# A change to a kernel

A Trainium2 kernel in raw Bass. Each change is traced through the code before it is run; then its result is given, and at the end why.

## The inputs

From the reference program:

~~~python
kernel_name = 'mk_decoder_preln_d1_seqx_r8_14fb7f'
~~~

The reference program's inputs, by name, type and shape:

~~~text
x: float32 [8, 128, 256]
ctx_2048: float32 [8, 128, 256]
mask_Bx1x2048_fk1: float32 [8, 1, 256]
L0_attn_w_qkv: float32 [768, 256]
L0_attn_w_out: float32 [256, 256]
L0_attn_w_c1: float32 [64, 256]
L0_attn_w_c2: float32 [1, 64]
L0_xattn_Wq: float32 [128, 128]
L0_xattn_bq: float32 [128]
L0_xattn_Wk: float32 [128, 128]
L0_xattn_bk: float32 [128]
L0_xattn_Wv: float32 [128, 128]
L0_xattn_bv: float32 [128]
L0_ffn_expert_bias: float32 [8]
L0_ffn_gate_w: float32 [8, 256]
L0_ffn_w1: float32 [8, 128, 256]
L0_ffn_w2: float32 [8, 256, 128]
L0_ffn_w3: float32 [8, 128, 256]
L0_ffn_sw1: float32 [128, 256]
L0_ffn_sw2: float32 [256, 128]
L0_ffn_sw3: float32 [128, 256]
~~~

## The kernel

This version passes the check below. Parts that the changes do not touch are left out, as marked.

~~~python
from contextlib import ExitStack
import concourse.bass as bass
from concourse import mybir
import numpy as np
F32 = mybir.dt.float32
BF16 = mybir.dt.bfloat16
ALU = mybir.AluOpType
ACT = mybir.ActivationFunctionType
AX = mybir.AxisListType
P = 128
B, D = 8, 256
PAIRS = B // 2
H = 16
HD1, HD2 = D // H, P // H
E = 8
KT = D // P
# ... lines 17 to 26 left out
HALF, U = P // 2, H // 2
ONES_BF16 = float(np.full(2, 0x3F80, np.uint16).view(np.float32)[0])
MASK_ROWS = 12
MASK_SLOTS = (6, 7)
# ... lines 31 to 54 stand in the diff
def wait(engine, sem, count):
    if count > 0:
        engine.wait_ge(sem, count)
def out_bank(j):
    return MISC if j else 1
# ... lines 60 to 66 stand in the diff
    def start(self, turn):
        self.base, self.n = turn * self.links, 0
# ... lines 69 to 74 left out
def decoder(nc, x, ctx_in, mask, wqkv, wout, wq, wk, wv, bq, bk, bv, ebias, gate, w13, w2,
            cos, sin, keep_qk, keep_kq, ident, lower, out):
    with ExitStack() as stack:
# ... lines 78 to 81 left out
        ps = stack.enter_context(nc.psum_tensor("ps", [P, 8, 512], F32))
# ... lines 83 to 94 left out
        id_f = sb("id_f", [P, P])
# ... lines 96 to 99 left out
        xr = sb("xr", [P, 3, 2, D])
# ... lines 101 to 134 left out
        mT2 = sb("mT2", [P, 2, D], BF16)
# ... lines 136 to 147 left out
        gates = sb("gates", [P, 2, E])
        gT = sb("gT", [E, D])
# ... lines 150 to 157 left out
        hT = sb("hT", [P, 2, D])
        keep_f = o1[:, 0].rearrange("p (n s) -> p n s", n=2)
        d_gates = nc.dram_tensor("d_gates", [E, D], F32).ap()
        d_mrow = nc.dram_tensor("d_mrow", [2, PAIRS, 2, 2, HD2, 2, D], BF16).ap()
# ... lines 162 to 230 left out
        max2_done = sem("max2_done")
        mp2_chain = sem("mp2_chain")
        mparts2_ready = sem("mparts2_ready")
        mT2_ps = sem("mT2_ps")
        mT2_sb = sem("mT2_sb")
        mrow2_ld = [sem(f"mrow2_ld{a}") for a in range(2)]
        scores_b2 = sem("scores_b2")
        exp2 = sem("exp2")
        values2 = sem("values2")
        o2_sb = sem("o2_sb")
        placed2 = sem("placed2")
        x2_chain = sem("x2_chain")
# ... lines 243 to 247 left out
        logits = sem("logits")
        ez_ready = sem("ez_ready")
# ... lines 250 to 252 left out
        gT_sb = sem("gT_sb")
        g_st = sem("g_st")
        g_ld = [sem(f"g_ld{q}") for q in range(E // 2)]
        up = sem("up")
        u_ready = sem("u_ready")
        th_ready = sem("th_ready")
        wu_ready = sem("wu_ready")
        h_ready = sem("h_ready")
        down = sem("down")
# ... lines 262 to 264 left out
        def x2_read(turn):
            return 3 * turn + 2
# ... lines 267 to 275 left out
        def _(sp):
# ... lines 277 to 304 left out
            def cross_mask_rows(i):
                for n in range(2):
                    for s in range(2):
                        rows = d_mrow[n, i, s].rearrange("j d a t -> (j d) (a t)").rearrange("r (o n) -> r o n", o=1)
                        sp.dma_start(stack2[i % 2][n][MASK_SLOTS[s]::STEP2].rearrange("r u a t -> r u (a t)"),
                                     rows.broadcast_to([2 * HD2, U, 2 * D])).then_inc(mask2_ld[i % 2], 16)
            def cross_max(i, a):
                sp.wait_ge(mT2_sb, 2 * i + a + 1)
                for half in range(2):
                    first = HALF * half + MAX_ROW2
                    sp.dma_start(stack2[i % 2][0][first:first + 2 * STEP2 + 1:STEP2, :, a, :],
                                 mT2[HALF * half:HALF * half + 3 * U, a, :]).then_inc(mrow2_ld[a], 16)
            def store(i):
                sp.wait_ge(x3_ready, i + 1)
                sp.dma_start(out[2 * i:2 * i + 2].rearrange("a s d -> s a d"), xr[:, i % 3]).then_inc(out_st, 16)
            def store_batch(turn, a):
                sp.wait_ge(x3_ready, turn + 1)
                sp.dma_start(out[2 * (PAIRS - 1) + a], xr[:, (PAIRS - 1) % 3, a, :]).then_inc(out_st, 16)
            def gates_store(turn, batches=BOTH):
                cols = columns(batches)
                sp.wait_ge(gT_sb, turn + 1)
                sp.dma_start(d_gates[:, cols], gT[:, cols]).then_inc(g_st, 16)
            def gates_load(turn, batches=BOTH):
                cols = columns(batches)
                sp.wait_ge(g_st, 16 * (turn + 1))
                for q in range(E // 2):
                    rows = d_gates[2 * q:2 * q + 2, cols].rearrange("(o e) t -> o e t", o=1)
                    sp.dma_start(g_bc[:, 2 * q:2 * q + 2, cols],
                                 rows.broadcast_to([P, 2, cols.stop - cols.start])).then_inc(g_ld[q], 16)
            def mask_rows_store():
                sp.wait_ge(mrow_chain, 11)
                for n, rows in enumerate((mrow_q, mrow_k)):
                    for a in range(2):
                        for j in range(2):
                            for s in range(2):
                                sp.dma_start(d_mrow[n, :, s, j, :, a, :],
                                             rows[PAIRS * a:PAIRS * (a + 1), HD2 * s:HD2 * (s + 1), :]).then_inc(mrow_st, 16)
            def body(i, has_experts, has_self, has_next):
# ... lines 343 to 376 left out
            sp.dma_start(id_f[:], ident).then_inc(ld_ident, 16)
            for n in range(3):
                cols = slice(D * n, D * (n + 1))
# ... lines 380 to 404 left out
            self_max(1)
            body(0, False, True, True)
# ... lines 407 to 415 stand in the diff
            store_batch(TURN1, 1)
            sp.wait_ge(out_st, 16 * (PAIRS + 1))
        @block.tensor
        def _(pe):
            def self_turn(j):
                pe.wait_ge(xn1_ready, j + 1)
                wait(pe, rope_read, 2 * min(j, 2))
                wait(pe, o2_sb, 2 * (j - 2))
# ... lines 424 to 428 left out
            def self_project(j, n):
# ... lines 430 to 438 left out
                else:
                    pe.wait_ge(x2_chain, x2_read(2 * (j - 3) + 1))
# ... lines 441 to 455 left out
            def self_max_scores(j, c):
# ... lines 457 to 461 left out
                elif c == 1:
# ... lines 463 to 466 left out
                    else:
                        pe.wait_ge(mT2_sb, 2 * (j - 1))
                else:
                    pe.wait_ge(max1_done, 8 * j + c - 1)
                bank = ps[:, SELF_BANKS[c % 2], :]
                pe.matmul(bank, id_b[:], keep_sb[:, 0].rearrange("p g s -> p (g s)"), start=True, stop=False,
                          skip_group_check=True)
                for n in range(4):
                    cols = slice(P * a, P * (a + 1))
# ... lines 476 to 479 left out
            def self_turn_max(j):
                pe.wait_ge(mparts1_ready, j + 1)
                mT = ps[:, MISC, :].bitcast(BF16)
# ... lines 483 to 485 left out
            def self_exp_scores(j, c, banks):
# ... lines 487 to 492 left out
                bank = ps[:, banks[c % len(banks)], :]
                pe.matmul(bank, id_b[:], keep_sb[:, 1].rearrange("p g s -> p (g s)"), start=True, stop=False,
                          skip_group_check=True)
                for n in range(4):
                    cols = slice(P * a, P * (a + 1))
# ... lines 498 to 512 left out
            def self_place(j, a):
# ... lines 514 to 520 left out
                else:
                    pe.wait_ge(x2_chain, x2_read(2 * (j - 2) + 1))
# ... lines 523 to 554 left out
            def cross_max_scores(i, a, u, pair):
# ... lines 556 to 561 left out
                        pe.wait_ge(exp1, 8)
                        pe.wait_ge(x1_ready, 1)
# ... lines 564 to 579 stand in the diff
                        rows = slice(HALF * half, HALF * (half + 1))
                        mm = pe.matmul(ps[:, PAIR_BANKS[pair] + half, D * t:D * (t + 1)],
                                       stack2[p][0][rows, u, a, P * t:P * (t + 1)],
                                       stack2[p][1][rows, u, a, :], start=True, stop=True)
# ... lines 584 to 590 stand in the diff
            def cross_exp_scores(i, a, u, pair):
# ... lines 592 to 598 stand in the diff
                elif u < 5 and u != 1:
                    pe.wait_ge(max2_done, 16 * i + (13, 14, 16)[u - 2])
                elif u > 4:
                    pe.wait_ge(exp2, 16 * i + u - 1)
                for t in range(2):
                    for half in range(2):
                        rows = slice(HALF * half, HALF * (half + 1))
                        mm = pe.matmul(ps[:, PAIR_BANKS[pair] + half, D * t:D * (t + 1)],
                                       stack2[p][1][rows, u, a, P * t:P * (t + 1)],
                                       stack2[p][0][rows, u, a, :], start=True, stop=True)
                mm.then_inc(scores_b2, 1)
            def cross_values(i, a, g, t):
                if t == 0:
                    pe.wait_ge(exp2, 16 * i + U * a + 2 * g + 2)
                    if g == 0:
                        pe.wait_ge(v2_ready, i + 1)
                        if a == 1:
# ... lines 616 to 623 stand in the diff
                    first = 32 * h - HD2 * (g % 2)
                    mm = pe.matmul(ps[32 * n:32 * n + 32, PV, D * (g // 2):D * (g // 2 + 1)],
                                   windows[:, first:first + 32], prob[:, h % 8, D * t:D * (t + 1)],
                                   start=(g % 2 == 0 and t == 0), stop=(g % 2 == 1 and t == 1), skip_group_check=True)
                if t == 1:
                    mm.then_inc(values2, 1)
            def cross_place(i, a):
                pe.wait_ge(o2_sb, 2 * i + a + 1)
                if a == 1 and i < PAIRS - 1:
# ... lines 633 to 638 stand in the diff
                    pe.wait_ge(u_ready, 9 * i)
                for q in range(2):
                    for g in range(2):
                        mm = pe.matmul(ps[HALF * g:HALF * (g + 1), place_bank(i, a), D * q:D * (q + 1)],
# ... lines 643 to 654 stand in the diff
                    pe.wait_ge(exp2, 16 * PAIRS)
# ... lines 656 to 666 stand in the diff
                for a in rows:
                    for k in range(KT):
                        mm = pe.matmul(ps[:, bank.logits, E * a:E * (a + 1)], xn3T[:, k, P * a:P * (a + 1)],
                                       gate_sb[:, k, :], start=(k == 0), stop=(k == KT - 1))
                mm.then_inc(logits, 1)
            def expert_up(i, n, batches=BOTH):
                e, u, cols = ORDER[n], 9 * i + n, columns(batches)
                if n > 1:
# ... lines 675 to 708 stand in the diff
            def body(i, has_experts, has_self, has_next):
                j, s, f = i + 1, i + 2, i - 1
# ... lines 711 to 776 left out
                for u in range(U + 2):
                    if u < U:
                        cross_exp_scores(i, 1, u, u % 2)
                    if has_next and u < 8:
                        self_max_scores(s, u)
                    if u >= 2:
# ... lines 783 to 790 stand in the diff
            self_turn(0)
            for n in range(2):
# ... lines 793 to 819 left out
            self_turn_max(1)
            body(0, False, True, True)
# ... lines 822 to 843 stand in the diff
            for k in range(E + 2):
                if k + 2 <= E:
                    expert_up(TURN1, k + 2, SECOND)
                if k > 0:
                    expert_down(TURN1, k - 1, SECOND)
        @block.scalar
        def _(act):
            def self_tokens(j):
                act.wait_ge(xT1_ps, j + 1)
                wait(act, up, 9 * (j - 3))
                act.copy(xn1T[:].rearrange("p k s -> p (k s)"), ps[:, UP0, :]).then_inc(xT1_sb, 1)
            def self_values_copy(j):
                act.wait_ge(v1_proj, j + 1)
                wait(act, values1, 8 * (j - 1))
# ... lines 858 to 861 left out
            def self_high(j):
                act.wait_ge(rope_done, 2 * j + 2)
                wait(act, stack1_ld, N_STACK1 * j)
                act.copy(parts1[:, 0], qk1[:]).then_inc(high1, 1)
            def self_mid(j):
                act.wait_ge(rest1_ready, j + 1)
                act.copy(parts1[:, 1], qk1[:]).then_inc(mid1, 1)
            def self_turn_max(j):
                act.wait_ge(mT1_ps, j + 1)
                act.copy(mT1[:], ps[0:3 * H, MISC, :].bitcast(BF16)[:, 0:D]).then_inc(mT1_sb, 1)
            def self_exponential(j, c, banks):
                act.wait_ge(scores_b1, 8 * j + c + 1)
                wait(act, values1, 8 * j + c - 1)
                act.activation(prob1[:, c % 2, :], ps[:, banks[c % len(banks)], :], ACT.Exp,
                               scale=float(HD1) ** -0.5).then_inc(exp1, 1)
            def self_out(j, a):
                act.wait_ge(values1, 8 * j + 4 * a + 4)
                wait(act, placed1, 2 * (j - 1) + a + 1)
                act.copy(o1[:, :, P * a:P * (a + 1)], ps[:, DOWN, :].rearrange("p (g s) -> p g s", g=4)
                         ).then_inc(o1_sb, 1)
# ... lines 882 to 888 stand in the diff
                if n % 2 == 0:
                    wait(act, values2, 8 * i + n // 2 - 1)
                bank = PAIR_BANKS[pair]
                act.activation(prob[:, 2 * (u % 4):2 * (u % 4) + 2, :], ps[:, bank:bank + 2, :], ACT.Exp).then_inc(exp2, 1)
            def cross_out(i, a):
                act.wait_ge(values2, 8 * i + 4 * a + 4)
                wait(act, placed2, 2 * i + a)
                act.copy(o2[:].rearrange("p g s -> p (g s)"), ps[:, PV, :]).then_inc(o2_sb, 1)
            def cross_high(c, n):
# ... lines 898 to 902 left out
                act.copy(parts2[:, 0], qk2[:]).then_inc(high2[n], 1)
            def cross_mid(c, n):
                act.wait_ge(rest2_ready[n], c + 1)
                act.copy(parts2[:, 1], qk2[:]).then_inc(mid2[n], 1)
            def experts_tokens(i, batches=BOTH):
# ... lines 908 to 930 stand in the diff
                    cross_out(f, 1)
                for c in range(8):
                    if has_self:
                        self_exponential(j, c, (MISC,))
                    if has_next and c == 0:
# ... lines 936 to 1008 left out
            self_turn_max(1)
            body(0, False, True, True)
# ... lines 1011 to 1024 stand in the diff
                    experts_gates(TURN1, SECOND)
            for n in range(E + 1):
                tanh_up(TURN1, n, SECOND)
        @block.gpsimd
        def _(pool):
            nc.gpsimd.memset(minus_half[:], -0.5).then_inc(small_fills, 1)
            def inverse_deviation(which, turn):
                pool.wait_ge(var_ready[which], turn + 1)
                nc.gpsimd.tensor_tensor(rstd[:], var_eps[:], minus_half[:], ALU.pow).then_inc(rstd_ready[which], 1)
# ... lines 1034 to 1039 left out
            def cross_mask_values(c):
                pool.wait_ge(v2t_ready, c + 1)
                wait(pool, values2, 8 * c)
                for n in range(4):
                    keep = m_col[:, c % 3, n // 2, n % 2:n % 2 + 1].rearrange("p (o u) -> p o u", o=1)
                    ins = nc.gpsimd.tensor_tensor(v2[:, n, :, 0:HD2], v2t[:, n, :].rearrange("p (h d) -> p h d", h=H),
                                                  keep.broadcast_to([P, H, HD2]), ALU.mult)
                ins.then_inc(v2_ready, 1)
            def cross_mask_scale(c):
                pool.wait_ge(mbc_ld[c % 3], 48 * (c // 3 + 1))
                wait(pool, qk2_done[0], c)
                nc.gpsimd.tensor_scalar(m_bcs[:], m_bc[:, c % 3], float(HD2) ** -0.5, None, ALU.mult
                                        ).then_inc(mbcs_ready, 1)
# ... lines 1053 to 1060 stand in the diff
                pool.wait_ge(high1, j + 1)
                pool.wait_ge(rope_done, 2 * j + 2)
# ... lines 1063 to 1074 left out
            def body(i, has_experts, has_self, has_next):
                j, s, f = i + 1, i + 2, i - 1
                cross_mask_values(i)
                if has_self:
                    cross_mask_scale(j)
                if has_experts:
                    inverse_deviation(2, f)
                if has_next:
                    self_sine(s)
                    self_rest(s)
                    self_low(s)
                for k in range(E + 1):
                    if has_experts:
                        expert_product(f, k)
                    if has_self and k == 2:
                        cross_rest(j, 1)
                    if has_self and k == 3:
                        cross_low(j, 1)
                    if has_self and k == 4:
                        inverse_deviation(1, j)
                    if has_self and k == 7:
                        cross_rest(j, 0)
                    if has_self and k == 8:
# ... lines 1098 to 1105 stand in the diff
            nc.gpsimd.memset(v1[:], 1.0).then_inc(fills1, 1)
            nc.gpsimd.memset(mparts1[:], 0.0).then_inc(fills1, 1)
# ... lines 1108 to 1117 left out
            nc.gpsimd.tensor_copy(own1[:].rearrange("p q (n d) -> p q n d", n=4),
                                  id_f[:].rearrange("p (n q d) -> p q n d", n=4, q=2)).then_inc(owns, 1)
            for q in range(2):
                nc.gpsimd.tensor_copy(own2[:, q].rearrange("p (j n d) -> p j n d", j=2, n=4),
                                      id_f[:].rearrange("p (n q j d) -> p q j n d", n=4, q=2, j=2)[:, q]).then_inc(owns, 1)
# ... lines 1123 to 1132 left out
            inverse_deviation(1, 0)
            cross_rest(0, 0)
            cross_low(0, 0)
            inverse_deviation(0, 2)
            body(0, False, True, True)
# ... lines 1138 to 1144 stand in the diff
                    inverse_deviation(2, TURN1)
            for n in range(E + 1):
                expert_product(TURN1, n, SECOND)
        @block.vector
        def _(dve):
            v = nc.vector
            ln = [Chain(dve, s, 2) for s in (ln1_chain, ln2_chain, ln3_chain)]
            def layer_norm(which, turn, src, xn, ready, batches=BOTH):
# ... lines 1153 to 1162 left out
                dve.wait_ge(rstd_ready[which], turn + 1)
# ... lines 1164 to 1169 left out
            def mask_rows():
# ... lines 1171 to 1189 left out
                for c in range(3):
                    src = mrow_q[:, c:c + 1, :]
# ... lines 1192 to 1203 left out
            def self_norm(j):
                dve.wait_ge(x_ld[j % 2], 16 * (j // 2 + 1))
                wait(dve, xT1_ps, j)
                wait(dve, q2_proj, j - 1)
                wait(dve, xT3_ps, j - 3)
# ... lines 1209 to 1231 left out
            def self_normalise(j, a):
                cols = slice(P * a, P * (a + 1))
                own = ps[:, (SEL, MISC)[a], :].rearrange("p (q c s) -> p q c s", q=2, c=KT)
                dve.wait_ge(placed1, 2 * j + a + 1)
                wait(dve, attn_ready, 2 * j + a)
                v.reciprocal(o1s[:], own[:, 1]).then_inc(o1_inverse, 1)
                dve.wait_ge(o1_inverse, 2 * j + a + 1)
                v.tensor_tensor(attnT[:, :, cols], own[:, 0], o1s[:], ALU.mult).then_inc(attn_ready, 1)
            def self_residual(j):
                dve.wait_ge(oproj, j + 1)
                wait(dve, out_st, 16 * (j - 2))
# ... lines 1243 to 1245 left out
            def cross_norm(c):
                dve.wait_ge(x1_ready, c + 1)
                dve.wait_ge(xT1_ps, min(c + 2, PAIRS))
                wait(dve, xT3_ps, c - 1)
                layer_norm(1, c, xr[:, c % 3], xn2, xn2_ready)
            def cross_key_bias(c):
                dve.wait_ge(k2_proj, c + 1)
                dve.wait_ge(mbc_ld[c % 3], 48 * (c // 3 + 1))
                wait(dve, parts2_ready[0], c)
# ... lines 1255 to 1266 left out
            def cross_value_bias(c):
                dve.wait_ge(v2_proj, c + 1)
                wait(dve, v2_ready, c)
# ... lines 1270 to 1272 left out
            def cross_max(i, a, u, pair):
                bank = PAIR_BANKS[pair]
                dve.wait_ge(scores_a2, 16 * i + U * a + u + 1)
                v.tensor_reduce(max2[:, a].rearrange("p t (j u) -> p j t u", j=2)[:, :, :, u],
                                ps[:, bank:bank + 2, :].rearrange("p j (t s) -> p j t s", t=2), AX.X, ALU.max
                                ).then_inc(max2_done, 1)
            def cross_max_parts(i, a):
                dve.wait_ge(max2_done, 16 * i + U * (a + 1))
                if i == 0 and a == 0:
                    dve.wait_ge(fills2, 3)
                parts = mparts2[:, a].rearrange("p t (j r) -> p (t j) r", j=2)
                max_parts(mp2, 2 * i + a, max2[:, a].rearrange("p t (j u) -> p (t j) u", j=2),
                          mrest2[:, a].rearrange("p t (j u) -> p (t j) u", j=2),
                          [parts[:, :, U * c:U * (c + 1)] for c in range(3)], mparts2_ready)
            def cross_out(i, a):
                x2c.start(2 * i + a)
                bank = place_bank(i, a)
                dve.wait_ge(placed2, 2 * i + a + 1)
                x2c.link(v.reciprocal(o2s[:], ps[:, bank, D:2 * D]))
                wait(dve, x2_ready, 2 * i + a)
                x2c.link(v.tensor_tensor(o2d[:], ps[:, bank, 0:D], o2s[:], ALU.mult))
                x2c.link(v.tensor_tensor(o2d[:], o2d[:], m_bc[:, i % 3, a, :], ALU.mult))
                v.tensor_tensor(xr[:, i % 3, a, :], xr[:, i % 3, a, :], o2d[:], ALU.add).then_inc(x2_ready, 1)
                x2c.end()
            route = Chain(dve, route_chain, 7)
            def experts_norm(i, batches=BOTH):
                p = (PAIRS - 1 if batches == SECOND else i) % 3
                dve.wait_ge(x2_ready, 2 * PAIRS if batches == SECOND else 2 * i + batches.stop)
                if batches == BOTH:
                    dve.wait_ge(xT1_ps, min(i + 4, PAIRS))
                layer_norm(2, i, xr[:, p], xn3, xn3_ready, batches)
# ... lines 1304 to 1313 stand in the diff
                    dve.wait_ge(g_ld[ORDER[n] // 2], 16 * (i + 1))
                    gate_row = g_bc[:, ORDER[n]:ORDER[n] + 1, cols]
                    ins = v.tensor_tensor(u13[:, n % 2, :, cols], src,
                                          gate_row.broadcast_to([P, 2, cols.stop - cols.start]), ALU.mult)
                ins.then_inc(u_ready, 1)
            def hidden(i, n, batches=BOTH):
# ... lines 1320 to 1327 stand in the diff
                b, nb = batches, batches.stop - batches.start
                dve.wait_ge(ez_ready, i + 1)
# ... lines 1330 to 1346 left out
                v.scalar_tensor_tensor(gates[:, b], rank[:, b], 2.0, score[:, b], ALU.is_lt, ALU.mult
                                       ).then_inc(gates_ready, 1)
                route.end()
# ... lines 1350 to 1356 stand in the diff
                j, s, f = i + 1, i + 2, i - 1
                if i == 0:
# ... lines 1359 to 1401 left out
                for kind, u, pair in JOBS:
                    if kind == "max":
                        cross_max(i, 1, u, pair)
                cross_max_parts(i, 1)
                if s + 1 < PAIRS:
                    self_norm(s + 1)
                if has_next:
# ... lines 1409 to 1417 stand in the diff
            dve.wait_ge(ld_keep, 32)
            v.tensor_copy(id_b[:], id_f[:]).then_inc(consts, 1)
# ... lines 1420 to 1448 left out
            self_norm(2)
            body(0, False, True, True)
# ... lines 1451 to 1469 stand in the diff
    inv = 1.0 / 10000.0 ** (np.arange(0, HD1, 2, dtype=np.float32) / HD1)
    angle = np.outer(inv, np.arange(P, dtype=np.float32)).astype(np.float32)
    sign = np.where(np.arange(HD1) % 2 == 0, -1.0, 1.0)[:, None]
    cos = np.repeat(np.tile(np.cos(angle), (2, 1)), U, axis=0).astype(np.float32)
# ... lines 1474 to 1477 left out
    return cos, sin, keep, np.ascontiguousarray(keep.T), np.eye(P, dtype=np.float32), lower
def kernel(**inputs):
# ... lines 1480 to 1485 left out
    rows = np.concatenate([own, D + own, 2 * D + np.arange(D)])
# ... lines 1487 to 1511 left out
~~~

## The check

Each version is built for the chip and then run in the instruction-level simulator with its race detector on. The run must end, and the outputs must be finite and agree with the reference within bounds. A version can fail by a data race, a semaphore race, a deadlock, NaN or inf, wrong values, a read of memory that it has not written, or a refusal by the build. The simulator fills memory that was never written with NaN and refuses most reads of bytes that still belong to an earlier tile.

## Change 1, to the kernel above

~~~diff
--- before.py
+++ after.py
@@ -31,24 +31,28 @@
 MAX_ROW2 = STEP2 * (MASK_ROWS - HD2) + MASK_SLOTS[1]
 UP0, UP1, MISC, DOWN = 4, 5, 6, 7
 PV, SEL = UP0, UP1
-KEY_BANK, VALUE_BANK, TURN_BANK = 2, 3, 0
+KEY_BANK, VALUE_BANK = 2, 3
 BOTH, FIRST, SECOND = slice(0, 2), slice(0, 1), slice(1, 2)
 TURN0, TURN1 = PAIRS - 1, PAIRS
 def columns(batches):
     return slice(P * batches.start, P * batches.stop)
 class Banks:
-    def __init__(self, up, logits, gates, down):
-        self.up, self.logits, self.gates, self.down = up, logits, gates, down
-def banks_of(batches):
+    def __init__(self, turn, up, logits, gates, down):
+        self.turn, self.up, self.logits, self.gates, self.down = turn, up, logits, gates, down
+def banks_of(i, batches):
     if batches == FIRST:
-        return Banks((MISC, DOWN), DOWN, SEL, SEL)
+        return Banks(3, (MISC, SEL), 3, 3, 2)
     if batches == SECOND:
-        return Banks((1, 3), 2, 2, PV)
-    return Banks((UP0, UP1), UP0, DOWN, DOWN)
+        return Banks(1, (1, 3), 1, PV, PV)
+    if i == PAIRS - 2:
+        return Banks(MISC, (MISC, SEL), MISC, DOWN, DOWN)
+    return Banks(UP0, (UP0, UP1), UP0, DOWN, DOWN)
 PAIR_BANKS = (0, 2, MISC)
 SELF_BANKS = (DOWN, MISC)
 JOBS = (("exp", 0, 0), ("max", 4, 1), ("exp", 1, 2), ("max", 5, 0), ("exp", 2, 1), ("max", 6, 2), ("exp", 3, 0),
         ("max", 7, 1), ("exp", 4, 1), ("exp", 5, 0), ("exp", 6, 1), ("exp", 7, 0))
+EARLY = ((0,), (1,), (2,), (3,), (), (), (), (4,), (5,), (6, 7))
+LAST_EXP = ((), (), (), (), (), (), (0,), (1, 2), (3, 4), (5,))
 LEAD = ((0, 1), (2,), (3,), (), (4,), (5,), (6,), (), (7,))
 LATE = ((), (), (), (0, 1), (), (2, 3), (4,), (5,), (6, 7))
 ORDER = (E,) + tuple(range(E))
@@ -60,7 +64,11 @@
 def query_bank(c):
     return MISC if c else KEY_BANK
 def place_bank(i, a):
-    return 0 if (i, a) == (PAIRS - 1, 1) else SEL
+    return (2, 0)[a] if i == PAIRS - 1 else SEL
+def turn_bank(i, a):
+    if i == PAIRS - 1:
+        return (MISC, 3)[a]
+    return (0, MISC)[a]
 class Chain:
     def __init__(self, engine, sem, links):
         self.engine, self.sem, self.links = engine, sem, links
@@ -407,9 +415,13 @@
             for i in range(1, PAIRS - 2):
                 body(i, True, True, True)
             body(PAIRS - 2, True, True, False)
-            body(PAIRS - 1, True, False, False)
+            cross_max(PAIRS - 1, 0)
+            gates_store(PAIRS - 2)
+            gates_load(PAIRS - 2)
+            cross_max(PAIRS - 1, 1)
             gates_store(TURN0, FIRST)
             gates_load(TURN0, FIRST)
+            store(PAIRS - 2)
             gates_store(TURN1, SECOND)
             gates_load(TURN1, SECOND)
             store_batch(TURN0, 0)
@@ -564,16 +576,23 @@
                 if a == 0 and u == 1 and i == 0:
                     pe.wait_ge(qk2_done[0], 1)
                     pe.wait_ge(v2t_ready, 1)
-                if a == 1 and u == 0:
+                if a == 1 and u == 0 and i < PAIRS - 1:
                     pe.wait_ge(mT2_sb, 2 * i + 1)
                 if a == 1 and u == 1 and i + 1 < PAIRS:
                     pe.wait_ge(qk2_done[1], i + 2)
                     pe.wait_ge(v2t_ready, i + 2)
-                if a == 0 and u < 2:
+                if i == PAIRS - 1:
+                    if a == 0 and u == 0:
+                        pe.wait_ge(mT2_sb, 2 * i)
+                    elif a == 1 and u == 0:
+                        pe.wait_ge(exp2, 16 * i)
+                    else:
+                        pe.wait_ge(max2_done, 16 * i + U * a + u)
+                elif a == 0 and u < 2:
                     wait(pe, exp2, 16 * i - 1 + u if i else 0)
                 elif a == 0 or u < 5:
                     pe.wait_ge(max2_done, 16 * i + U * a + u - 1 + (a and u == 4))
-                if a == 1 and u > 4:
+                if a == 1 and u > 4 and i < PAIRS - 1:
                     pe.wait_ge(exp2, 16 * i + u - 4)
                 for t in range(2):
                     for half in range(2):
@@ -584,7 +603,7 @@
                 mm.then_inc(scores_a2, 1)
             def cross_turn_max(i, a):
                 pe.wait_ge(mparts2_ready, 2 * i + a + 1)
-                mT = ps[:, (TURN_BANK, MISC)[a], :].bitcast(BF16)
+                mT = ps[:, turn_bank(i, a), :].bitcast(BF16)
                 for t in range(2):
                     mm = pe.transpose(mT[:, P * t:P * (t + 1)], mparts2[:, a, t], id_b[:])
                 mm.then_inc(mT2_ps, 1)
@@ -592,7 +611,9 @@
                 p = i % 2
                 if u == 0:
                     pe.wait_ge(mrow2_ld[a], 32 * (i + 1))
-                if a == 1:
+                if i == PAIRS - 1:
+                    pe.wait_ge(exp2, 16 * i + U * a + u - (a == 0 and u == 0))
+                elif a == 1:
                     pe.wait_ge(exp2, 16 * i + U + max(u - 1, 0))
                 elif u == 0:
                     pe.wait_ge(max2_done, 16 * i + 11)
@@ -616,8 +637,10 @@
                             pe.wait_ge(o2_sb, 2 * i + 1)
                         elif i == 0:
                             pe.wait_ge(rope_read, 6)
+                        elif i < PAIRS - 1:
+                            pe.wait_ge(u_ready, 9 * i)
                         else:
-                            pe.wait_ge(u_ready, 9 * i)
+                            pe.wait_ge(o2_sb, 2 * i)
                 windows = v2[:, 2 * a + t].rearrange("p h c -> p (h c)")
                 for n in range(4):
                     h = 4 * g + n
@@ -633,6 +656,8 @@
                     pe.wait_ge(x2_chain, x2_read(2 * i))
                 elif a == 1:
                     pe.wait_ge(exp2, 16 * PAIRS)
+                elif i == PAIRS - 1:
+                    pe.wait_ge(mparts2_ready, 2 * PAIRS)
                 elif i == 0:
                     pe.wait_ge(attn_ready, 3)
                 else:
@@ -643,12 +668,14 @@
                                        own2[:, q], o2[:, g, :], start=True, stop=True)
                 mm.then_inc(placed2, 1)
             def experts_turn(i, batches=BOTH):
-                bank, rows = banks_of(batches), range(batches.start, batches.stop)
+                bank, rows = banks_of(i, batches), range(batches.start, batches.stop)
                 if batches == BOTH:
                     if i + 3 < PAIRS:
                         pe.wait_ge(rope_read, 2 * (i + 4))
+                    elif i + 2 < PAIRS:
+                        pe.wait_ge(o2_sb, 2 * i + 2)
                     else:
-                        pe.wait_ge(o2_sb, 2 * i + 2)
+                        pe.wait_ge(mT2_sb, 2 * PAIRS - 1)
                 elif batches == FIRST:
                     pe.wait_ge(mT2_sb, 2 * PAIRS)
                 else:
@@ -656,11 +683,11 @@
                 pe.wait_ge(xn3_ready, i + 1)
                 for k in range(KT):
                     for a in rows:
-                        mm = pe.transpose(ps[:, bank.up[0], D * k + P * a:D * k + P * (a + 1)],
+                        mm = pe.transpose(ps[:, bank.turn, D * k + P * a:D * k + P * (a + 1)],
                                           xn3[:, a, P * k:P * (k + 1)], id_f[:])
                 mm.then_inc(xT3_ps, 1)
             def experts_score(i, batches=BOTH):
-                bank, rows = banks_of(batches), range(batches.start, batches.stop)
+                bank, rows = banks_of(i, batches), range(batches.start, batches.stop)
                 pe.wait_ge(xT3_sb, i + 1)
                 if i == 0:
                     pe.wait_ge(ld_gate, 16 * 3)
@@ -675,34 +702,35 @@
                     pe.wait_ge(u_ready, u - 1)
                 if u == 0:
                     pe.wait_ge(ld_experts, 16 * 6)
-                if n == 0 and batches == BOTH:
+                if n == 0:
                     pe.wait_ge(ez_ready, i + 1)
+                    wait(pe, u_ready, 9 * i)
                 if n == 1 and batches == BOTH:
                     if i + 2 < PAIRS:
                         pe.wait_ge(attn_ready, 2 * (i + 2) + 1)
                     else:
                         pe.wait_ge(x2_chain, x2_read(2 * i + 1))
-                if n == 1 and batches == FIRST:
-                    pe.wait_ge(ez_ready, i + 1)
+                if n == 1 and batches == SECOND:
+                    pe.wait_ge(gT_sb, TURN0 + 1)
                 for w in range(2):
                     for k in range(KT):
-                        mm = pe.matmul(ps[:, banks_of(batches).up[n % 2], D * w + cols.start:D * w + cols.stop],
+                        mm = pe.matmul(ps[:, banks_of(i, batches).up[n % 2], D * w + cols.start:D * w + cols.stop],
                                        w13_sb[:, e, k, w, :], xn3T[:, k, cols], start=(k == 0), stop=(k == KT - 1))
                 mm.then_inc(up, 1)
             def experts_gates(i, batches=BOTH):
                 pe.wait_ge(gates_ready, i + 1)
-                if batches == FIRST:
-                    pe.wait_ge(x2_chain, x2_read(2 * i))
                 for a in range(batches.start, batches.stop):
-                    mm = pe.transpose(ps[0:E, banks_of(batches).gates, D + P * a:D + P * (a + 1)], gates[:, a, :], id_f[:])
+                    mm = pe.transpose(ps[0:E, banks_of(i, batches).gates, D + P * a:D + P * (a + 1)], gates[:, a, :], id_f[:])
                 mm.then_inc(g_ps, 1)
             def expert_down(i, n, batches=BOTH):
                 e = ORDER[n]
                 pe.wait_ge(h_ready, 9 * i + n + 1)
                 if n == 0:
                     pe.wait_ge(gT_sb, i + 1)
+                if n == 0 and batches == FIRST:
+                    pe.wait_ge(x2_chain, x2_read(2 * i))
                 for a in range(batches.start, batches.stop):
-                    mm = pe.matmul(ps[:, banks_of(batches).down, D * a:D * (a + 1)], hT[:, n % 2, P * a:P * (a + 1)],
+                    mm = pe.matmul(ps[:, banks_of(i, batches).down, D * a:D * (a + 1)], hT[:, n % 2, P * a:P * (a + 1)],
                                    w2_sb[:, e, :], start=(n == 0 and a == batches.start), stop=(n == E),
                                    skip_group_check=True)
                 mm.then_inc(down, 1)
@@ -783,8 +811,9 @@
                         cross_values(i, 1, (u - 2) // 2, u % 2)
                     if u == 2:
                         cross_place(i, 0)
-                    if i == PAIRS - 1 and u == U:
-                        experts_turn(TURN0, FIRST)
+                    if has_self and not has_next:
+                        for n in EARLY[u]:
+                            cross_max_scores(j, 0, n, 2)
                 if has_next:
                     self_turn_max(s)
             pe.wait_ge(ld_ident, 16)
@@ -822,22 +851,69 @@
             for i in range(1, PAIRS - 2):
                 body(i, True, True, True)
             body(PAIRS - 2, True, True, False)
-            body(PAIRS - 1, True, False, False)
-            experts_score(TURN0, FIRST)
+            last = PAIRS - 1
+            cross_place(last - 1, 1)
+            cross_max_scores(last, 1, 0, 1)
+            cross_turn_max(last, 0)
+            cross_exp_scores(last, 0, 0, 0)
+            cross_max_scores(last, 1, 1, 1)
+            cross_exp_scores(last, 0, 1, 0)
+            experts_turn(last - 1)
+            cross_exp_scores(last, 0, 2, 0)
+            for t in range(2):
+                cross_values(last, 0, 0, t)
+            experts_score(last - 1)
+            cross_max_scores(last, 1, 2, 1)
+            cross_exp_scores(last, 0, 3, 0)
+            expert_up(last - 1, 0)
+            experts_gates(last - 1)
+            expert_up(last - 1, 1)
+            for k in range(E + 2):
+                if k + 2 <= E:
+                    expert_up(last - 1, k + 2)
+                if k < 4:
+                    cross_exp_scores(last, 0, k + 4, 0)
+                if k in (0, 2, 4):
+                    for t in range(2):
+                        cross_values(last, 0, k // 2 + 1, t)
+                if k < 5:
+                    cross_max_scores(last, 1, k + 3, 1)
+                if k == 5:
+                    cross_place(last, 0)
+                    cross_turn_max(last, 1)
+                if k > 0:
+                    expert_down(last - 1, k - 1)
+                for u in LAST_EXP[k]:
+                    cross_exp_scores(last, 1, u, 0)
+                    if u in (2, 4):
+                        for t in range(2):
+                            cross_values(last, 1, u // 2 - 1, t)
+                if k == 7:
+                    experts_turn(TURN0, FIRST)
+                if k == 8:
+                    experts_score(TURN0, FIRST)
             expert_up(TURN0, 0, FIRST)
-            cross_place(PAIRS - 1, 1)
+            cross_exp_scores(last, 1, 6, 0)
+            for t in range(2):
+                cross_values(last, 1, 2, t)
             expert_up(TURN0, 1, FIRST)
             experts_gates(TURN0, FIRST)
+            cross_exp_scores(last, 1, 7, 0)
             for k in range(E + 2):
                 if k + 2 <= E:
                     expert_up(TURN0, k + 2, FIRST)
+                if k == 0:
+                    for t in range(2):
+                        cross_values(last, 1, 3, t)
                 if k > 0:
                     expert_down(TURN0, k - 1, FIRST)
-                if k == 3:
+                if k == 1:
+                    cross_place(last, 1)
+                if k == 4:
                     experts_turn(TURN1, SECOND)
-                if k == 4:
+                if k == 5:
                     experts_score(TURN1, SECOND)
-                if k == 7:
+                if k == 8:
                     experts_gates(TURN1, SECOND)
             for n in range(2):
                 expert_up(TURN1, n, SECOND)
@@ -882,7 +958,7 @@
             def turn_max(i, a):
                 act.wait_ge(mT2_ps, 2 * i + a + 1)
                 wait(act, mrow2_ld[a], 32 * i)
-                act.copy(mT2[:, a, :], ps[:, (TURN_BANK, MISC)[a], :].bitcast(BF16)[:, 0:D]).then_inc(mT2_sb, 1)
+                act.copy(mT2[:, a, :], ps[:, turn_bank(i, a), :].bitcast(BF16)[:, 0:D]).then_inc(mT2_sb, 1)
             def exponential(i, a, u, pair):
                 n = U * a + u
                 act.wait_ge(scores_b2, 16 * i + n + 1)
@@ -908,23 +984,22 @@
                 cols = columns(batches)
                 act.wait_ge(xT3_ps, i + 1)
                 act.copy(xn3T[:, :, cols],
-                         ps[:, banks_of(batches).up[0], :].rearrange("p (k s) -> p k s", k=KT)[:, :, cols]
+                         ps[:, banks_of(i, batches).turn, :].rearrange("p (k s) -> p k s", k=KT)[:, :, cols]
                          ).then_inc(xT3_sb, 1)
             def experts_logits(i, batches=BOTH):
                 act.wait_ge(logits, i + 1)
                 act.activation(ez[:, batches, :].rearrange("p a e -> p (a e)"),
-                               ps[:, banks_of(batches).logits, E * batches.start:E * batches.stop], ACT.Exp, scale=-1.0
+                               ps[:, banks_of(i, batches).logits, E * batches.start:E * batches.stop], ACT.Exp, scale=-1.0
                                ).then_inc(ez_ready, 1)
             def tanh_up(i, n, batches=BOTH):
                 cols = columns(batches)
                 act.wait_ge(u_ready, 9 * i + n + 1)
-                if n >= 2 or batches == SECOND:
-                    act.wait_ge(h_ready, 9 * i + n - 1)
+                wait(act, h_ready, 9 * i + max(n - 1, 0))
                 act.activation(tanh_u[:, n % 2, cols], u13[:, n % 2, 0, cols], ACT.Tanh, scale=0.5).then_inc(th_ready, 1)
             def experts_gates(i, batches=BOTH):
                 cols = columns(batches)
                 act.wait_ge(g_ps, i + 1)
-                act.copy(gT[:, cols], ps[0:E, banks_of(batches).gates, D + cols.start:D + cols.stop]).then_inc(gT_sb, 1)
+                act.copy(gT[:, cols], ps[0:E, banks_of(i, batches).gates, D + cols.start:D + cols.stop]).then_inc(gT_sb, 1)
             def body(i, has_experts, has_self, has_next):
                 j, s, f = i + 1, i + 2, i - 1
                 if has_experts:
@@ -1011,14 +1086,38 @@
             for i in range(1, PAIRS - 2):
                 body(i, True, True, True)
             body(PAIRS - 2, True, True, False)
-            body(PAIRS - 1, True, False, False)
-            experts_tokens(TURN0, FIRST)
+            last = PAIRS - 1
+            cross_out(last - 1, 1)
+            turn_max(last, 0)
+            exponential(last, 0, 0, 0)
+            exponential(last, 0, 1, 0)
+            experts_tokens(last - 1)
+            exponential(last, 0, 2, 0)
+            experts_logits(last - 1)
+            exponential(last, 0, 3, 0)
+            experts_gates(last - 1)
+            for k in range(E + 1):
+                tanh_up(last - 1, k)
+                if k < 4:
+                    exponential(last, 0, k + 4, 0)
+                if k == 4:
+                    cross_out(last, 0)
+                if k == 5:
+                    turn_max(last, 1)
+                if k == 8:
+                    experts_tokens(TURN0, FIRST)
+                for u in LAST_EXP[k]:
+                    exponential(last, 1, u, 0)
             experts_logits(TURN0, FIRST)
-            cross_out(PAIRS - 1, 1)
+            exponential(last, 1, 5, 0)
+            exponential(last, 1, 6, 0)
             experts_gates(TURN0, FIRST)
+            exponential(last, 1, 7, 0)
             for n in range(E + 1):
                 tanh_up(TURN0, n, FIRST)
-                if n == 3:
+                if n == 0:
+                    cross_out(last, 1)
+                if n == 4:
                     experts_tokens(TURN1, SECOND)
                     experts_logits(TURN1, SECOND)
                 if n == 7:
@@ -1053,8 +1152,7 @@
             def expert_product(i, n, batches=BOTH):
                 u, cols = 9 * i + n, columns(batches)
                 pool.wait_ge(u_ready, u + 1)
-                if n >= 2 or batches == SECOND:
-                    pool.wait_ge(h_ready, u - 1)
+                wait(pool, h_ready, 9 * i + max(n - 1, 0))
                 nc.gpsimd.tensor_tensor(u_times_u3[:, n % 2, cols], u13[:, n % 2, 0, cols], u13[:, n % 2, 1, cols], ALU.mult
                                         ).then_inc(wu_ready, 1)
             def self_rest(j):
@@ -1098,8 +1196,6 @@
                         cross_low(j, 0)
                 if s + 1 < PAIRS:
                     inverse_deviation(0, s + 1)
-                if i == PAIRS - 1:
-                    inverse_deviation(2, TURN0)
             pool.wait_ge(small_fills, 1)
             inverse_deviation(0, 0)
             pool.wait_ge(xn1_ready, 1)
@@ -1138,7 +1234,12 @@
             for i in range(1, PAIRS - 2):
                 body(i, True, True, True)
             body(PAIRS - 2, True, True, False)
-            body(PAIRS - 1, True, False, False)
+            cross_mask_values(PAIRS - 1)
+            inverse_deviation(2, PAIRS - 2)
+            for n in range(E + 1):
+                expert_product(PAIRS - 2, n)
+                if n == 7:
+                    inverse_deviation(2, TURN0)
             for n in range(E + 1):
                 expert_product(TURN0, n, FIRST)
                 if n == 1:
@@ -1304,10 +1405,9 @@
             def read_up(i, n, batches=BOTH):
                 cols = columns(batches)
                 dve.wait_ge(up, 9 * i + n + 1)
-                if n >= 2 or batches == SECOND:
-                    dve.wait_ge(th_ready, 9 * i + n - 1)
-                    dve.wait_ge(wu_ready, 9 * i + n - 1)
-                src = ps[:, banks_of(batches).up[n % 2], :].rearrange("p (w t) -> p w t", w=2)[:, :, cols]
+                wait(dve, th_ready, 9 * i + max(n - 1, 0))
+                wait(dve, wu_ready, 9 * i + max(n - 1, 0))
+                src = ps[:, banks_of(i, batches).up[n % 2], :].rearrange("p (w t) -> p w t", w=2)[:, :, cols]
                 if ORDER[n] == E:
                     ins = v.tensor_copy(u13[:, n % 2, :, cols], src)
                 else:
@@ -1320,8 +1420,7 @@
                 cols = columns(batches)
                 dve.wait_ge(th_ready, 9 * i + n + 1)
                 dve.wait_ge(wu_ready, 9 * i + n + 1)
-                if n >= 2 or batches == SECOND:
-                    dve.wait_ge(down, 9 * i + n - 1)
+                wait(dve, down, 9 * i + max(n - 1, 0))
                 v.scalar_tensor_tensor(hT[:, n % 2, cols], tanh_u[:, n % 2, cols], 1.0, u_times_u3[:, n % 2, cols],
                                        ALU.add, ALU.mult).then_inc(h_ready, 1)
             def experts_route(i, batches=BOTH):
@@ -1350,7 +1449,7 @@
             def experts_finish(i, batches=BOTH):
                 p = (PAIRS - 1 if batches == SECOND else i) % 3
                 dve.wait_ge(down, 9 * (i + 1))
-                v.scalar_tensor_tensor(xr[:, p, batches], ps[:, banks_of(batches).down, :]
+                v.scalar_tensor_tensor(xr[:, p, batches], ps[:, banks_of(i, batches).down, :]
                                        .rearrange("p (a d) -> p a d", a=2)[:, batches], 0.5,
                                        xr[:, p, batches], ALU.mult, ALU.add).then_inc(x3_ready, 1)
             def body(i, has_experts, has_self, has_next):
@@ -1409,9 +1508,14 @@
                     for c in range(8):
                         self_max(s, c)
                     self_max_parts(s)
+                if has_self and not has_next:
+                    for u in range(4):
+                        cross_max(j, 0, u, 2)
                 cross_out(i, 0)
-                if i == PAIRS - 1:
-                    experts_norm(TURN0, FIRST)
+                if has_self and not has_next:
+                    for u in range(4, U):
+                        cross_max(j, 0, u, 2)
+                    cross_max_parts(j, 0)
             dve.wait_ge(small_fills, 1)
             self_norm(0)
             dve.wait_ge(ld_ident, 16)
@@ -1451,19 +1555,39 @@
             for i in range(1, PAIRS - 2):
                 body(i, True, True, True)
             body(PAIRS - 2, True, True, False)
-            body(PAIRS - 1, True, False, False)
+            last = PAIRS - 1
+            cross_out(last - 1, 1)
+            cross_max(last, 1, 0, 1)
+            experts_norm(last - 1)
+            for u in (1, 2):
+                cross_max(last, 1, u, 1)
+            experts_route(last - 1)
+            read_up(last - 1, 0)
+            for k in range(E + 1):
+                if k < E:
+                    read_up(last - 1, k + 1)
+                hidden(last - 1, k)
+                if k < 5:
+                    cross_max(last, 1, k + 3, 1)
+                if k == 4:
+                    cross_max_parts(last, 1)
+                if k == 5:
+                    cross_out(last, 0)
+                if k == 6:
+                    experts_norm(TURN0, FIRST)
             experts_route(TURN0, FIRST)
+            experts_finish(last - 1)
             for turn, batches in ((TURN0, FIRST), (TURN1, SECOND)):
                 read_up(turn, 0, batches)
-                if batches == FIRST:
-                    cross_out(PAIRS - 1, 1)
                 for k in range(E + 1):
                     if k < E:
                         read_up(turn, k + 1, batches)
                     hidden(turn, k, batches)
-                    if k == 1 and batches == FIRST:
+                    if k == 0 and batches == FIRST:
+                        cross_out(PAIRS - 1, 1)
+                    if k == 2 and batches == FIRST:
                         experts_norm(TURN1, SECOND)
-                    if k == 5 and batches == FIRST:
+                    if k == 6 and batches == FIRST:
                         experts_route(TURN1, SECOND)
                 experts_finish(turn, batches)
 def _tables():
~~~

### Trace

1. Hunks, in order.
 - Bank tables: `Banks` gains `turn`. Turn 2 (BOTH) uses turn 6, up (6,5), logits 6, gates 7, down 7. TURN0 (turn 3) uses 3, (6,5), 3, 3, 2. TURN1 (turn 4) uses 1, (1,3), 1, 4, 4. `EARLY` and `LAST_EXP` are new.
 - `place_bank(3,a)` is 2 or 0; `turn_bank(3,a)` is 6 or 3.
 - SP: `body(3)` is replaced by explicit mask-max, gate and store calls.
 - PE: waits of `cross_max_scores`, `cross_exp_scores`, `cross_values`, `cross_place`, the expert functions; EARLY scores in body 2; an unrolled tail.
 - ACT, Pool, DVE: matching tails; slot waits become `9*i+max(n-1,0)`.

2. EARLY in body 2. `cross_max_scores(3,0,u,2)` writes banks 6 and 7. At u=0 it waits `mT2_sb >= 6`, which is the copy of `turn_max(2,1)` out of bank 6. That copy follows `mparts2_ready` 6, so the DVE reads of the (2,1) maxima are over, bank 7's pair-2 ones included. For u>0 the wait is `max2_done >= 48+u`, the reduction of u-1, which suits one pair of banks. Does `experts_finish(1)` still read bank 7? Its place in the DVE body, and the stack-load waits in lines 556 to 561, are left out; nothing printed contradicts the order.

3. Can EARLY stop DVE? DVE does maxima 0..3, then `cross_out(2,0)` needing `placed2 >= 5`, then 4..7. PE scores 0..2, with `cross_place(2,0)` just before score 2, and 3; score 4 at u=7 wants 52, met by maximum 3. Score 5 wants 53, after `cross_out`, whose place is already issued. No circle.
 Is `mparts2[:, 0]` overwritten under the transpose of (2,0)? DVE has waited on later matmul increments, and the Trainium skill's TensorE page states that matmuls start and complete in program order; a transpose is a matmul there.

4. Tail start. `cross_max_scores(3,1,0,1)` waits `exp2 >= 48`, so both pairs are drained of turn 2. `cross_turn_max(3,0)` into bank 6 waits `mparts2_ready >= 7`, after all (3,0) maxima. `cross_exp_scores(3,0,0)` waits 47, the exponential of u=6 in pair 0; each later one waits `48+8a+u`, the previous exponential. Score (3,1,u) waits `56+u`, the previous maximum.
 `experts_turn(2)` writes bank 6 after `mT2_sb >= 7`, the ACT copy from bank 6. Logits in 6 follow `xT3_sb`; `expert_up(2,0)` in 6 follows `ez_ready >= 3`. `expert_up(2,1)` in 5 waits `x2_read(5)` = 17, both reads of bank 5 by `cross_out(2,1)`. Values (3,0) reach bank 4 after `o2_sb >= 6`, the copy of (2,1); turn 2 no longer uses bank 4.
 `gates(2)` writes bank 7, whose last readers were the (3,0) maxima, over before `mparts2_ready` 7. `expert_down(2,0)` follows `gT_sb >= 3`.

5. Run the turn-2 loop. k=0: up 2 wants `u_ready` 19 (`read_up(2,0)`, before the DVE loop); exp score 4 wants 52, the exponential of 3, ahead of `tanh_up(2,0)` on ACT; max 3 wants 59, maximum 2, before `experts_route`.
 k=1: up 3 wants 20, `read_up(2,1)`, needing gates from SP. SP has only `cross_max(3,0)` ahead, already released. Max 4 wants 60, maximum 3 in DVE's k=0.
 k=4: values g=3 want `exp2` 56, issued by ACT at its k=3; max 7 wants 63.
 k=5: place (3,0) wants `o2_sb` 7 (ACT k=4) and `mparts2_ready` 8 (DVE k=4). Bank 2 is free then, and bank 3 for `turn_max(3,1)`. DVE's k=5 `cross_out(3,0)` is fed by this place.
 k=6: exp score (3,1,0) wants `mrow2_ld[1]` 128; SP passes gates of turn 2 and sees `mT2_sb` 8 from ACT k=5.

6. Does `experts_norm(TURN0)` at DVE k=6 deadlock on Pool? Pool makes `inverse_deviation(2,3)` after product 7, needing `u_ready` 26 and `h_ready` 24. DVE has issued `read_up(2,7)` (26) and `hidden(2,5)` (24) earlier. Closed.
 PE k=7: scores 1, 2 want 57, 58; values (3,1,0) want 58, and ACT k=6 and k=7 supply these. `experts_turn(TURN0)` into bank 3 wants `mT2_sb` 8, the copy from bank 3. ACT k=8 `experts_tokens` overwrites `xn3T` after `xT3_ps` 4, behind `expert_up(2,8)` in PE order.
 k=8: scores 3, 4 want 59, 60, values g=1 want 60, logits follow `xT3_sb` 4. k=9: score 5 wants 61. ACT then runs logits, exponentials 5 and 6, gates, 7, the order in which PE supplies them.

7. Between turns. `expert_up(3,0)` wants `u_ready` 27, so bank 6 has been read by `read_up(2,8)`. Slot 0 of `u13`, `tanh_u` and `hT` passes from n=8 to n=0: the new thresholds give 27 for `th_ready`, `wu_ready`, `h_ready` and `down`, exactly the completion of (2,8). For n=1, slot 1's last user is n=7, count 26, covered by 27.
 Is `gT` overwritten while turn 2 stores it? Turn 3's copy follows `gates_ready` 4, which follows DVE's waits on `g_ld` 48, hence `g_st`.

8. TURN0 loop. `expert_down(3,0)` into bank 2 waits `x2_read(6)` = 20, both DVE reads of bank 2. `cross_place(3,1)` in bank 0 waits `exp2 >= 64`. DVE's k=0 `cross_out(3,1)` needs it; PE's k=1 first needs `u_ready` 29 and `h_ready` 28, both earlier on DVE.
 `experts_turn(TURN1)` at k=4 uses bank 1, after all exponentials; `xn3_ready` 5 comes from DVE k=2, with Pool's deviation at n=1. ACT's n=4 tokens wait on PE k=4, whose `down(3,3)` needs `th_ready` 31, already given. Logits at PE k=5 need `u_ready` 33 and `h_ready` 32, both reachable with tanh 4 done.
 Gates at PE k=8 need `down(3,7)`, hence tanh 7, which ACT issues before waiting `g_ps` 5. Their bank 4 was read by `cross_out(3,1)`, enforced by `o2_sb >= 8` in the place.
 TURN1 up 1 in bank 3 waits `gT_sb` 4, the last read there; up 0 in bank 1 waits `ez_ready` 5.

9. SP and counters. `x3_ready` rises 3, 4, 5 for turns 2, 3, 4, since DVE calls `experts_finish(2)` before TURN0's loop. `store(2)` after TURN0's gates wants 3, which needs only `down` 27. `out_st` reaches 80 with five stores. `g_st` and `g_ld` are each waited at full multiples before the next use.

10. Weighing. No fault appears on printed lines. The riskiest new access is the EARLY write of banks 6 and 7 during body 2, closed by `pe.wait_ge(mT2_sb, 2 * i)` and the `max2_done` ladder. What remains open is hidden body code: whether the stack of turn 3 can be ready that early without PE waiting in a circle. The forecast is a pass.

Verdict before the run: it passes the check (chance of passing: 82 in 100).

### Result

The version deadlocked.

~~~text
DeadlockException: Deadlock detected!
simulate(): machine quiescent with 30 timeline(s) still parked — deadlock:
  Core 0: DVE waits for PL, PL waits for DVE.
  Core 0: DVE is stuck at I-4483 (EventSemaphore, just before kernel.py:1424): wu_ready (Sem218) is 29 and must be >= 30. PL I-3401 (TensorTensor, kernel.py:1156) would add 1, but comes 2 instructions after I-3398, where PL is stuck; 15 more instructions would add to it.
  Core 0: PL is stuck at I-3398 (TensorTensor, kernel.py:1132): var_ready2 (Sem125) is 4 and must be >= 5. DVE I-4491 (TensorScalarPtr, kernel.py:1263) would add 1, but comes 5 instructions after I-4483, where DVE is stuck.
  Core 0: SP is stuck at I-325 (DMACopy, kernel.py:334): gT_sb (Sem209) is 4 and must be >= 5
~~~

## Trying a fix

DVE is stuck before `hidden(TURN0, 2)`: it wants `wu_ready >= 9*3+2+1`, which is 30, and the semaphore is 29. That count lacks Pool's product 2. Pool, after product 1, is stuck in `inverse_deviation(2, TURN1)`, wanting `var_ready[2]` 5 where it is 4. The missing increment belongs to `experts_norm(TURN1, SECOND)`, which change 1 has at `k == 2`, behind the very `hidden` that waits. Pool's `if n == 1:` stayed put, so each waits for the other. SP's `gT_sb` 4 of 5 only follows from this.

Pool has to give product 2 before the deviation. Moving Pool's call to `n == 2` does that and keeps the new DVE order. The other printed pair, deviation after product 7 and norm at `k == 6`, has no circle: `read_up(2, 7)` precedes that norm.

~~~diff
--- before.py
+++ after.py
@@ -1243,5 +1243,5 @@
             for n in range(E + 1):
                 expert_product(TURN0, n, FIRST)
-                if n == 1:
+                if n == 2:
                     inverse_deviation(2, TURN1)
             for n in range(E + 1):
~~~

Product 2 wants `u_ready` 30 and `h_ready` 28, both issued on DVE at or before k=1. It lifts `wu_ready` to 30, so `hidden` 2 runs, then the norm's variance releases Pool. Product 3 comes after the deviation, and DVE first wants it at k=3, past the norm. No count or memory use changes. The remaining risk is a race or stall late in TURN0 or TURN1 that this deadlock hid; a pass is likelier. Chance of passing: 81 in 100.

The patched version passed the check.

The pass confirms that product 2 ahead of the deviation ends the circle, and that no later fault in TURN0 or TURN1 fails this check; the patched version was not run on a chip. The patch cures the fault and keeps the new DVE order. It gives up nothing of the deviation: with the norm behind `hidden` 2, the deviation could not run before product 2 in any case. Putting the DVE norm back at `k == 1` would also break the circle, but undoes a line of the change.

## Why change 1 failed

The rule comes from the code's wait counts and in-order queues: what a queue must receive before it can make a signal may not stand behind its partner's wait for that signal. Before the change the norm followed `hidden(3,1)`, whose product Pool issued before its wait. The Trainium skill's hang page lists unsatisfiable semaphore waits as a cause of hangs, so a chip would be expected to hang too; not run.

The trace in hindsight. Step 8 went wrong: "`xn3_ready` 5 comes from DVE k=2, with Pool's deviation at n=1." It set the two places side by side and assumed they fit, without listing what the Vector queue must finish before its k=2 norm. `hidden(turn, k, batches)` stands before that norm and needs a Pool product of its own.

For TURN0, step 6 had checked only what Pool's product 7 needs from the Vector queue, `u_ready` 26 and `h_ready` 24. The other direction holds there too: product 7 precedes the deviation and gives `wu_ready` 26, while `hidden(2,6)` needs only 25. Counting that other direction for TURN1 would have shown the circle; repeating step 6 alone would not, since product 1 needs only `u_ready` 29 and `h_ready` 27, both supplied before the stuck wait. The diff also showed the Vector norm moving from k=1 to k=2, while Pool's `if n == 1:` stayed as an unchanged context line.

Step 10 then placed the risk in the EARLY scores; the failing run got past them to TURN0, and the patched version passed with them in place. Its "No fault appears on printed lines" was false.

To carry over. When a change moves a signal later in its queue, or the partner's wait for it earlier, recount what the signalling engine must receive before the signal, and check that the partner issues all of its share ahead of that wait.
